# Macaron block with 4-bit feed-forward weights and attention, 2048 tokens

A Trainium2 kernel in raw Bass, and a series of changes to it. Each change is traced through the code, then its result is given.

The kernel runs a feed-forward phase, attention over two sequences of 1024 tokens, and a second feed-forward phase, in rounds of 512 rows. The sync engine loads rows into `xn` or `xn_odd` and stores results to `stream` or `out`; the DVE and Pool normalise the rows, and the PE transposes them into PSUM banks with `turn`. Operands are split into high and low parts by ScalarE and by the DVE or Pool, and each product is three matmul passes. The 4-bit weights are unpacked on the chip, and their scales and zeros come from tables that DMAs assemble in `tab_gu` and `tab_d`. All engines run their own streams, ordered only by hand-written semaphore counts such as `s_ln`, `s_qkvlo`, `s_turn` and `s_tab`.

## The inputs

The reference program's inputs, by name, type and shape:

~~~text
L0_attn_x: float32 [2, 1024, 512]
L0_attn_Wqkv: float32 [512, 384]
L0_attn_bqkv: float32 [384]
L0_attn_Wo: float32 [128, 512]
L0_attn_bo: float32 [512]
L0_ffn_gate_qweight: int32 [64, 1376]
L0_ffn_gate_scales: float32 [4, 1376]
L0_ffn_gate_qzeros: int32 [4, 172]
L0_ffn_gate_g_idx: int32 [512]
L0_ffn_up_qweight: int32 [64, 1376]
L0_ffn_up_scales: float32 [4, 1376]
L0_ffn_up_qzeros: int32 [4, 172]
L0_ffn_up_g_idx: int32 [512]
L0_ffn_down_qweight: int32 [172, 512]
L0_ffn_down_scales: float32 [10, 512]
L0_ffn_down_qzeros: int32 [10, 64]
L0_ffn_down_g_idx: int32 [1376]
~~~

## The kernel

This version passes the check below. Parts that the changes do not touch are left out, as marked.

~~~python
from contextlib import ExitStack
import numpy as np
import concourse.bass as bass
from concourse import mybir
F32 = mybir.dt.float32
F32R = mybir.dt.float32r
BF16 = mybir.dt.bfloat16
I32 = mybir.dt.int32
ALU = mybir.AluOpType
ACT = mybir.ActivationFunctionType
AX_X = mybir.AxisListType.X
P = 128
TOKENS, HID, INTER = 2048, 512, 1376
PACK, BITS, GROUP = 8, 4, 128
ROWS = 512
ROUNDS = TOKENS // ROWS
RT = ROWS // P
KT = HID // P
NT = -(-INTER // P)
GK, GD = HID // GROUP, INTER // GROUP
HEAD = HID // 4
SEQ = 1024
QT = SEQ // P
EPS = 1e-5
SCALE = float(np.float32(1.0) / np.sqrt(np.float32(HEAD)))
PASSES = ((0, 0), (0, 1), (1, 0))
UNITS = 3 * NT
QSLOTS = 6
ITEM_QKV = UNITS
ITEM_O = UNITS + KT
ITEM_FFN = (0, UNITS + KT + 1)
Z_ROW = 32
FOLD = 64
D_TILES = 6
D_COLS = D_TILES * P
D_FROM = INTER - D_COLS
def width(i):
    return min(P, INTER - i * P)
def macaron(nc, x, w_qkv, b_qkv, w_o, b_o, packed, scales, zeros, g_idx, ident, shifts, groups, out):
    ctx = ExitStack()
    with ctx:
        at = [-(-nc.sbuf_base // 64) * 64]
        def place(name, shape, dtype, offset=None):
            size = int(np.prod(shape[1:])) * (2 if dtype == BF16 else 4)
            t = nc.alloc_sbuf_tensor_at(name, shape, dtype, offset=at[0] if offset is None else offset)
            if offset is None:
                at[0] += -(-size // 32) * 32
            return t
# ... lines 49 to 61 left out
        tab_gu = place("tab_gu", [P, INTER], BF16)
        tab_d = place("tab_d", [P, HID], BF16)
        oh_gu = place("oh_gu", [P, HID], BF16)
        oh_d = place("oh_d", [P, D_COLS], BF16)
# ... lines 66 to 79 left out
        def scratch(name, shape, dtype):
            t = place(name, shape, dtype, free[0])
            free[0] += -(-int(np.prod(shape[1:])) * (2 if dtype == BF16 else 4) // 32) * 32
            return t
        SC = GK * INTER // P
        ZP = 16
        ZC = GK * INTER // PACK // ZP
        SP_D, SC_D = 8 * GD, HID // 8
        ZP_D, ZC_D = 4 * GD, HID // PACK // 4
        cuts = []
        for kind, n_p, n_c, z_p, z_c in (("gu", P, 2 * SC, 2 * ZP, ZC), ("d", SP_D, SC_D, ZP_D, ZC_D)):
            cuts.append((
                scratch(f"sc_{kind}", [P, n_c], F32)[0:n_p, :],
                scratch(f"rest_{kind}", [P, n_c], F32)[0:n_p, :],
# ... lines 94 to 101 left out
        def place_over(name, shape, dtype):
            t = place(name, shape, dtype, over[0])
            over[0] += int(np.prod(shape[1:])) * 4
            return t
# ... lines 106 to 109 left out
        kT = place_over("kT", [P, 2, SEQ], F32R)
        vt = place_over("vt", [P, ROWS], F32)
        v = place_over("v", [P, 2, QT, HEAD], F32R)
        pr = place_over("pr", [P, 2, SEQ], F32)
        pT = place_over("pT", [P, 2, 2, QT, 2 * P], F32R)
        oT = place_over("oT", [P, 2, 2, 2 * P], F32R)
        xT_odd = place_over("xT_odd", [P, 2, KT, ROWS], F32R)
        osb = place_over("osb", [P, 2, HID], F32)
        mx = place_over("mx", [P, QT], F32)
# ... lines 119 to 122 left out
        def x_rows(t):
            return xn_odd if isinstance(t, int) and t in (5, 7) else xn
        def x_turned(t):
            return xT_odd if isinstance(t, int) and t in (5, 7) else xT
        XN_LOADS = {6: 5, 7: 2, 8: 6}
        ps = ctx.enter_context(nc.psum_tensor("ps", [P, 8, 512], F32))
        TURN_BANK = (2, 3, 0, 1)
        Z_BANK, S_BANK, DOWN_BANK = 2, 3, 4
        def turn_bank(t, k):
            return 4 + k if isinstance(t, int) and t == 0 else TURN_BANK[k]
        PT_BANK, PV_BANK, OUT_BANK, VT_BANK = 2, 0, 1, 3
        V_BANK, Q_BANK, K_BANK = 4, 5, 6
        stream = nc.dram_tensor("stream", [2 * TOKENS, HID], F32, kind="Internal").ap()
        def sem(name):
            return ctx.enter_context(nc.semaphore(name))
        d_small, d_cut_gu, d_cut_d, d_idx_gu, d_idx_d, d_xn, d_xn_odd, d_bqkv, d_wo, d_bo = (
            sem(n) for n in ("d_small", "d_cut_gu", "d_cut_d", "d_idx_gu", "d_idx_d", "d_xn", "d_xn_odd", "d_bqkv", "d_wo", "d_bo"))
        d_q = [sem(f"d_q{n}") for n in range(QSLOTS)]
        d_tab = [sem(f"d_tab{n}") for n in range(4)]
        d_wf = [sem(f"d_wf{n}") for n in range(2)]
        d_x0 = [sem(f"d_x0{n}") for n in range(RT)]
        d_res = [sem(f"d_res{n}") for n in range(RT)]
        d_st = [sem(f"d_st{n}") for n in range(RT)]
        s_gate, s_up, s_down, s_turn, s_sz = (sem(n) for n in ("s_gate", "s_up", "s_down", "s_turn", "s_sz"))
        s_qkv, s_vturn, s_score, s_pturn, s_pv, s_proj = (
            sem(n) for n in ("s_qkv", "s_vturn", "s_score", "s_pturn", "s_pv", "s_proj"))
        s_silu, s_hhi, s_xhi, s_whi, s_qkvhi, s_exp, s_phi, s_ohi, s_out = (
            sem(n) for n in ("s_silu", "s_hhi", "s_xhi", "s_whi", "s_qkvhi", "s_exp", "s_phi", "s_ohi", "s_out"))
        s_h, s_hlo, s_xlo, s_sum, s_bn, s_var, s_ln, s_int, s_unp, s_wf, s_tab, s_oh = (
            sem(n) for n in ("s_h", "s_hlo", "s_xlo", "s_sum", "s_bn", "s_var", "s_ln", "s_int", "s_unp", "s_wf", "s_tab", "s_oh"))
        s_qkvlo, s_max, s_nmx, s_plo, s_olo, s_rinv, s_last = (
            sem(n) for n in ("s_qkvlo", "s_max", "s_nmx", "s_plo", "s_olo", "s_rinv", "s_last"))
        s_cst, s_cut, s_ohd, s_rstd, s_wlo, s_xb, s_att = (
            sem(n) for n in ("s_cst", "s_cut", "s_ohd", "s_rstd", "s_wlo", "s_xb", "s_att"))
        def by_dve(b, j):
            return b == 1 and j >= QT - 2
        def out_bank(b, j):
            return DOWN_BANK + j % 2 if by_dve(b, j) else OUT_BANK
        def f32(ap):
            return ap.bitcast(F32)
        def unit(u):
            return u % 3, u // 3
        def unit_view(u, flat):
            m, i = unit(u)
            if m == 2:
                return flat[0:width(i), :]
            return flat.rearrange("p (k c) -> p k c", k=KT)[:, :, 0:width(i)]
        def unit_weights(u, half):
            m, i = unit(u)
            if m == 2:
                return wd[0:width(i), i, half, :]
            return wgu[:, i, half, m, :, 0:width(i)]
        q_count = [0] * QSLOTS
        q_ready = {}
        for n in range(2 * UNITS):
            q_count[n % QSLOTS] += 16 * (1 if n % 3 == 2 else KT)
            q_ready[n] = q_count[n % QSLOTS]
        src_of = (x, stream[TOKENS:2 * TOKENS, :])
        dst_of = (stream[0:TOKENS, :], out)
        def row_tiles(dram, first):
            return dram[bass.ds(first, ROWS), :].rearrange("(r p) c -> p r c", p=P)
        def flat(ap, n_cols):
            return ap.rearrange("g n -> (g n)").rearrange("(p c) -> p c", c=n_cols)
        def table(eng, m, at_row=0):
            if m == 2:
                (_, _, _, parts, _, _, zb), dst, g, done = cuts[1], tab_d, GD, d_tab[3 if at_row else 2]
            else:
                (_, _, _, parts, _, _, zb), dst, g, done, at_row = cuts[0], tab_gu, GK, d_tab[m], FOLD * m
                parts, zb = parts[:, :, m * SC:(m + 1) * SC], zb[m * ZP:(m + 1) * ZP, :, :]
            for j in range(3):
                eng.dma_start(dst[at_row + j * g:at_row + (j + 1) * g, :], parts[:, j, :]).then_inc(done, 16)
            row = at_row + Z_ROW
            eng.dma_start(dst[row:row + g, :], zb.rearrange("p c j -> p (c j)")).then_inc(done, 16)
        def maker(eng, semaphore):
            made = [0]
            def step(*instructions):
                for make in instructions:
                    make().then_inc(semaphore, 1)
                    made[0] += 1
                eng.wait_ge(semaphore, made[0])
            return step
        CUT_STEPS, ZERO_STEPS = 5, PACK + 1
        def cut_scales(eng, step, sc, rest, rest2, parts, zq, zi, zb):
            step(lambda: eng.tensor_copy(parts[:, 0, :], sc))
            step(lambda: eng.tensor_tensor(out=rest, in0=sc, in1=parts[:, 0, :], op=ALU.subtract))
            step(lambda: eng.tensor_copy(parts[:, 1, :], rest))
            step(lambda: eng.tensor_tensor(out=rest2, in0=rest, in1=parts[:, 1, :], op=ALU.subtract))
            step(lambda: eng.tensor_copy(parts[:, 2, :], rest2))
        def unpack_zeros(eng, step, sc, rest, rest2, parts, zq, zi, zb):
            step(*(lambda j=j: eng.tensor_scalar(zi[:, :, j], zq, BITS * j, 15, ALU.logical_shift_right, ALU.bitwise_and)
                   for j in range(PACK)))
            step(lambda: eng.tensor_scalar(zb.rearrange("p c j -> p (c j)"), zi.rearrange("p c j -> p (c j)"),
                                           1.0, None, ALU.add))
        def clamp_and_compare(eng, step, cols, n_groups, which, dst):
            step(lambda: eng.tensor_scalar(idf[:, cols], idx[:, cols], -float(n_groups), n_groups - 1.0, ALU.max, ALU.min))
            step(lambda: eng.tensor_scalar(dst, idf[:, cols], grp[:, which + 2:which + 3], None, ALU.is_equal))
        def one_hot(eng, step, cols, which, dst):
            step(lambda: eng.scalar_tensor_tensor(out=dst, in0=idf[:, cols], scalar=grp[:, which:which + 1], in1=dst,
                                                  op0=ALU.is_equal, op1=ALU.add))
        GU_COLS, DOWN_COLS = slice(0, HID), slice(HID, HID + D_COLS)
        block = ctx.enter_context(nc.Block())
        @block.sync
        def _(sp):
            def load_round(dram, first, t):
                odd = x_rows(t) is xn_odd
                sp.wait_ge(s_turn, KT * (t - (1 if odd or t in (6, 8) else 0)) if isinstance(t, int) else KT * t)
                sp.dma_start(x_rows(t)[:, :, :], row_tiles(dram, first)).then_inc(d_xn_odd if odd else d_xn, 16)
            def load_residual(dram, first, t, slots=range(RT)):
                for r in slots:
                    row = first + r * P
                    sp.wait_ge(d_st[r], 16 * t)
                    sp.dma_start(xres[:, r, :], dram[bass.ds(row, P), :]).then_inc(d_res[r], 16)
            def load_units(phase, units):
                for u in units:
                    n = UNITS * phase + u
                    m, i = unit(u)
                    s = n % QSLOTS
                    if u >= QSLOTS:
                        sp.wait_ge(s_int, n - QSLOTS + 1)
                    kt = range(1) if m == 2 else range(KT)
                    for k in kt:
                        if m == 2:
                            rows = packed[2][i * 16:i * 16 + width(i) // PACK, :]
                            dst = unit_view(u, qs[:, s, :, :].rearrange("p k c -> p (k c)"))
                        else:
                            rows = packed[m][k * 16:(k + 1) * 16, i * P:i * P + width(i)]
                            dst = qs[:, s, k, 0:width(i)]
                        n_rows, n_cols = rows.shape
                        src = rows.rearrange("r (o c) -> r o c", o=1).to_broadcast([n_rows, PACK, n_cols])
                        sp.dma_start(dst, src).then_inc(d_q[s], 16)
            def store_round(dram, first, f):
                for r in range(RT):
                    row = first + r * P
                    count = RT * f + r + 1
                    if not isinstance(count, int):
                        count = sp.to_reg(count)
                        sp.wait_ge(s_tab, 5)
                    sp.wait_ge(s_sum, count)
                    sp.dma_start(dram[bass.ds(row, P), :], xres[:, r, :]).then_inc(d_st[r], 16)
            (sc_gu, _, _, parts_gu, zq_gu, _, zb_gu), (sc_d, _, _, parts_d, zq_d, _, zb_d) = cuts
            for m in range(2):
                sp.dma_start(sc_gu[:, m * SC:(m + 1) * SC], flat(scales[m], SC)).then_inc(d_cut_gu, 16)
            for m in range(2):
                sp.dma_start(zq_gu[m * ZP:(m + 1) * ZP, :], flat(zeros[m], ZC)).then_inc(d_cut_gu, 16)
            sp.dma_start(sc_d, flat(scales[2], SC_D)).then_inc(d_cut_d, 16)
            sp.dma_start(zq_d, flat(zeros[2], ZC_D)).then_inc(d_cut_d, 16)
            sp.dma_start(grp[:, :], groups).then_inc(d_small, 16)
            sp.dma_start(shift[:, :], shifts).then_inc(d_small, 16)
            sp.dma_start(idt[:, :], ident).then_inc(d_small, 16)
            load_units(0, [0])
            sp.wait_ge(s_tab, CUT_STEPS + ZERO_STEPS)
            table(sp, 1)
            load_units(0, [1, 2])
            sp.wait_ge(s_cut, CUT_STEPS)
            sp.wait_ge(s_tab, CUT_STEPS + 2 * ZERO_STEPS)
            table(sp, 2)
            load_units(0, [3])
            table(sp, 2, FOLD)
            def ffn(phase):
                src, dst = (x, stream[TOKENS:2 * TOKENS, :])[phase], (stream[0:TOKENS, :], out)[phase]
                t0, f0 = 8 * phase, 4 * phase
                load_round(src, ROWS, t0 + 1)
                if phase == 0:
                    for r in range(RT):
                        sp.dma_start(xres[:, r, :], src[r * P:(r + 1) * P, :]).then_inc(d_res[r], 16)
                    load_units(0, range(4, UNITS))
                else:
                    load_residual(src, 0, t0)
                    load_units(1, range(QSLOTS, UNITS))
                store_round(dst, 0, f0)
                with sp.Fori(0, ROUNDS - 2) as before:
                    c = before + 1
                    load_round(src, ROWS * (c + 1), t0 + c + 1)
                    load_residual(src, ROWS * c, t0 + c)
                    store_round(dst, ROWS * c, f0 + c)
                c = ROUNDS - 1
                if phase == 0:
                    load_round(stream, 0, t0 + ROUNDS)
                load_residual(src, ROWS * c, t0 + c)
                if phase == 0:
                    for k in range(KT):
                        item = ITEM_QKV + k
                        sp.wait_ge(s_wlo, item - 1)
                        sp.dma_start(wf[:, item % 2, 0:3 * HEAD], w_qkv[k * P:(k + 1) * P, :]).then_inc(d_wf[item % 2], 16)
                    sp.wait_ge(s_up, NT * c + 4)
                    load_round(stream, ROWS, 5)
                    sp.wait_ge(s_up, NT * c + 6)
                    sp.wait_ge(s_wlo, ITEM_O - 1)
                    sp.dma_start(wf[:, ITEM_O % 2, :], w_o).then_inc(d_wo, 16)
                    sp.dma_start(bo[:, :], b_o.rearrange("(o n) -> o n", o=1).to_broadcast([P, HID])).then_inc(d_bo, 16)
                store_round(dst, ROWS * c, f0 + c)
            ffn(0)
            for b in range(2):
                t = 4 + 2 * b
                base = 2 * ROWS * b
                if b == 0:
                    load_round(stream, base + 2 * ROWS, t + 2)
                load_residual(stream, base, t)
                if b == 0:
                    load_round(stream, base + 3 * ROWS, t + 3)
                else:
                    sp.wait_ge(s_qkv, 3 * ROUNDS)
                    load_units(1, range(QSLOTS))
                def store(j):
                    if by_dve(b, j):
                        sp.wait_ge(s_last, j - QT + 3)
                    else:
                        sp.wait_ge(s_att, QT * b + j + 1)
                    row = TOKENS + base + j * P
                    sp.dma_start(stream[row:row + P, :], xres[:, j % RT, :]).then_inc(d_st[j % RT], 16)
                store(0)
                for j in range(1, RT):
                    store(j)
                    load_residual(stream, base + ROWS, t + 1, [j - 1])
                load_residual(stream, base + ROWS, t + 1, [RT - 1])
                if b == 0:
                    load_round(stream, TOKENS, t + 4)
                for j in range(RT, QT):
                    store(j)
# ... lines 342 to 345 left out
        def _(pe):
            def product(bank_ap, lhs, rhs, first, last):
                for n, (a, b) in enumerate(PASSES):
                    mm = pe.matmul(bank_ap, lhs(a), rhs(b), start=first and n == 0, stop=last and n == 2)
                return mm
            def turn(t, kts):
                for k in kts:
                    for r in range(RT):
                        mm = pe.transpose(ps[:, turn_bank(t, k), r * P:(r + 1) * P], x_rows(t)[:, r, k * P:(k + 1) * P],
                                          idt[:, :])
                    mm.then_inc(s_turn, 1)
            def gate_up(i, m, pair, kts=range(KT), by_tile=False):
                w = width(i)
                for k in kts:
                    if by_tile:
                        pe.wait_ge(s_xlo, k + 1)
                    mm = product(ps[0:w, 2 * pair + m, :], lambda h: wgu[:, i, h, m, k, 0:w], lambda h: xT[:, h, k, :],
                                 k == 0, k == KT - 1)
                if k == KT - 1:
                    mm.then_inc((s_gate, s_up)[m], 1)
            def down(i, n):
                w = width(i)
                pe.wait_ge(s_hlo, n + 1)
                for r in range(RT):
                    mm = product(ps[:, DOWN_BANK + r, :], lambda h: hT[0:w, i % 2, h, r * P:(r + 1) * P],
                                 lambda h: wd[0:w, i, h, :], i == 0, i == NT - 1)
                mm.then_inc(s_down, 1)
            def scales_zeros(phase, u):
                if u >= UNITS:
                    return
                m, i = unit(u)
                w = width(i)
                if u:
                    if phase == 0 and u in (2, 3 * D_TILES + 2):
                        if u == 2:
                            pe.wait_ge(s_oh, 4)
                        pe.wait_ge(d_tab[2 if u == 2 else 3], 64)
                    pe.wait_ge(s_wf, UNITS * phase + u)
                g = (GK, GK, GD)[m]
                row = FOLD if m == 1 or (m == 2 and i >= D_TILES) else 0
                for rows, bank in ((slice(row + Z_ROW, row + Z_ROW + g), Z_BANK), (slice(row, row + 3 * g), S_BANK)):
                    if m == 2:
                        col = i * P - (D_FROM if row else 0)
                        mm = pe.matmul(ps[0:w, bank, :], oh_d[rows, col:col + w], tab_d[rows, :], start=True, stop=True)
                    else:
                        for k in range(KT):
                            mm = pe.matmul(ps[:, bank, k * P:k * P + w], oh_gu[rows, k * P:(k + 1) * P],
                                           tab_gu[rows, i * P:i * P + w], start=True, stop=True)
                mm.then_inc(s_sz, 1)
            def ffn_round(phase, c, dequant, turn_next):
                f, t, item = 4 * phase + c, 8 * phase + c, ITEM_FFN[phase]
                if dequant and phase == 0:
                    pe.wait_ge(d_tab[1], 64)
                    scales_zeros(phase, 1)
                else:
                    pe.wait_ge(s_xlo, KT * (t + 1))
                for i in range(NT):
                    n = NT * f + i
                    pair = 0 if dequant else i % 2
                    if dequant:
                        pe.wait_ge(s_wlo, item + 3 * i + 1)
                        if i:
                            pe.wait_ge(s_h, n)
                    elif i >= 2:
                        pe.wait_ge(s_h, n - 1)
                    if dequant and i == 0:
                        for m in range(2):
                            if m:
                                pe.wait_ge(s_wlo, item + 2)
                            for half in range(2):
                                gate_up(0, m, pair, (2 * half, 2 * half + 1), by_tile=phase == 0 and m == 0)
                                scales_zeros(phase, 2 + 2 * m + half)
                        continue
                    gate_up(i, 0, pair)
# ... lines 420 to 429 left out
                    if i == 1:
                        if not dequant:
                            pe.wait_ge(s_sum, RT * f)
                        elif phase:
                            pe.wait_ge(s_last, 2)
                    if dequant:
# ... lines 436 to 454 left out
            def qkv_product(a, j, bank):
                src = x_turned(4 + a)
                for k in range(KT):
                    if j == 2:
                        pe.wait_ge(s_xlo, KT * (4 + a) + k + 1)
                    mm = product(ps[:, bank, :], lambda h: wq[:, h, k, j * HEAD:(j + 1) * HEAD], lambda h: src[:, h, k, :],
                                 k == 0, k == KT - 1)
                mm.then_inc(s_qkv, 1)
            def qkv(a):
                t = 4 + a
                if a == 0:
                    pe.wait_ge(s_ln, RT * (t + 2))
                    pe.wait_ge(s_xlo, KT * (t + 1))
                    turn(t + 1, range(KT))
                    pe.wait_ge(s_sum, RT * ROUNDS - 3)
                    pe.wait_ge(s_wlo, ITEM_O)
                if a % 2:
                    pe.wait_ge(s_qkvhi, 4 * (a - 1) + 1)
                if a != 2:
                    qkv_product(a, 2, V_BANK)
                if a:
                    pe.wait_ge(s_ln, RT * (t + 2))
                    turn(t + 1, (0, 1))
                else:
                    pe.wait_ge(s_sum, RT * ROUNDS)
                if a % 2:
                    pe.wait_ge(s_qkvlo, 3 * (a - 1) + 1)
                qkv_product(a, 0, Q_BANK)
                if a % 2:
                    pe.wait_ge(s_qkvlo, 3 * (a - 1) + 2)
                qkv_product(a, 1, K_BANK)
                if a:
                    turn(t + 1, (2, 3))
                pe.wait_ge(s_qkvhi, 4 * a + 1)
                pe.wait_ge(s_xlo, KT * (t + 1) + 2)
                for r in range(RT):
                    mm = pe.transpose(ps[:, VT_BANK, r * P:(r + 1) * P], vt[:, r * P:(r + 1) * P], idt[:, :])
                mm.then_inc(s_vturn, 1)
            def score(b, j):
                m = QT * b + j
                if j >= 2:
                    pe.wait_ge(s_exp, m - 1)
                for half in range(2):
                    mm = product(ps[:, 4 + 2 * (j % 2) + half, :], lambda h: qT[:, h, j * P:(j + 1) * P],
                                 lambda h: kT[:, h, half * 512:(half + 1) * 512], True, True)
                mm.then_inc(s_score, 1)
            def turn_p(b, j):
                m = QT * b + j
                pe.wait_ge(s_exp, m + 1)
                for half in range(2):
                    if j:
                        pe.wait_ge(s_plo, 2 * m + half - 1)
                    for k in range(4):
                        c = half * 4 + k
                        mm = pe.transpose(ps[:, PT_BANK + half, k * P:(k + 1) * P], pr[:, j % 2, c * P:(c + 1) * P], idt[:, :])
                    mm.then_inc(s_pturn, 1)
            def pv(b, g):
                pe.wait_ge(s_plo, 2 * QT * b + 4 * g + 4)
                if g:
                    pe.wait_ge(s_olo, 4 * b + g)
                for c in range(QT):
                    mm = product(ps[:, PV_BANK, 0:2 * P], lambda h: v[:, h, c, :], lambda h: pT[:, g % 2, h, c, :],
                                 c == 0, c == QT - 1)
                mm.then_inc(s_pv, 1)
            def project(b, j):
                g = j // 2
                pe.wait_ge(s_olo, 4 * b + g + 1)
                if j and not by_dve(b, j):
                    pe.wait_ge(s_out, QT * b + j)
                product(ps[:, out_bank(b, j), :], lambda h: oT[:, g % 2, h, (j % 2) * P:(j % 2 + 1) * P],
                        lambda h: wo[:, h, :], True, True).then_inc(s_proj, 1)
            pe.wait_ge(d_tab[0], 64)
            pe.wait_ge(s_oh, 3)
            scales_zeros(0, 0)
# ... lines 529 to 534 left out
            for b in range(2):
                qkv(2 * b)
                qkv(2 * b + 1)
                pe.wait_ge(s_qkvlo, 3 * (2 * b + 1) + 2)
                score(b, 0)
                score(b, 1)
                pe.wait_ge(s_qkvlo, 3 * (2 * b + 2))
                pe.wait_ge(s_xlo, KT * (7 + 2 * b))
                for g in range(QT // 2):
# ... lines 544 to 553 left out
                    if g:
                        project(b, 2 * g - 1)
                    if b and g == 3:
                        pe.wait_ge(s_plo, 4 * QT)
                        scales_zeros(1, 0)
# ... lines 559 to 574 left out
        def _(act):
            def x_hi(t, kts=range(KT)):
                for k in kts:
                    act.wait_ge(s_turn, KT * t + k + 1)
                    act.activation(x_turned(t)[:, 0, k, :], ps[:, turn_bank(t, k), :], ACT.Copy).then_inc(s_xhi, 1)
            def w_hi(phase, u):
                if u >= UNITS:
                    return
                item = ITEM_FFN[phase] + u
                act.wait_ge(s_wf, UNITS * phase + u + 1)
                act.activation(unit_weights(u, 0), unit_view(u, wf[:, item % 2, :]), ACT.Copy).then_inc(s_whi, 1)
# ... lines 586 to 616 left out
            for m, dst, n, src, d_idx in (
# ... lines 618 to 620 left out
                    (2, idx[FOLD:P, HID:HID + D_COLS], D_COLS, g_idx[2][D_FROM:INTER], d_idx_d)):
                act.dma_start(dst, src.rearrange("(o n) -> o n", o=1).to_broadcast([FOLD, n])).then_inc(d_idx, 16)
            act.wait_ge(s_tab, CUT_STEPS + ZERO_STEPS)
            table(act, 0)
            act.dma_start(bqkv[:, :], b_qkv.rearrange("(j p) -> p j", p=P), allow_slow_non_contiguous=True).then_inc(d_bqkv, 16)
# ... lines 626 to 633 left out
            def p_hi(b, j):
                m, g = QT * b + j, j // 2
                for half in range(2):
                    act.wait_ge(s_pturn, 2 * m + half + 1)
                    if g >= 2 and j % 2 == 0 and half == 0:
                        act.wait_ge(s_pv, 4 * b + g - 1)
                    act.activation(pT[:, g % 2, 0, 4 * half:4 * half + 4, (j % 2) * P:(j % 2 + 1) * P],
                                   ps[:, PT_BANK + half, :].rearrange("p (k c) -> p k c", k=4), ACT.Copy).then_inc(s_phi, 1)
            def exp(b, j):
                m = QT * b + j
                act.wait_ge(s_nmx, m + 1)
                if j >= 2:
                    act.wait_ge(s_pturn, 2 * m - 2)
                act.activation(pr[:, j % 2, :], ps[:, 4 + 2 * (j % 2):6 + 2 * (j % 2), :].rearrange("p a c -> p (a c)"), ACT.Exp,
                               bias=nmx[:, j:j + 1], scale=SCALE, accum_out=sums[:, j:j + 1]).then_inc(s_exp, 1)
            def scaled(b, j):
                m = QT * b + j
                act.wait_ge(s_rinv, m + 1)
                act.wait_ge(s_proj, m + 1)
                if m >= 2:
                    act.wait_ge(s_att, m - 1)
                act.activation(osb[:, j % 2, :], ps[:, OUT_BANK, :], ACT.Copy, scale=rinv[:, j:j + 1]).then_inc(s_out, 1)
            def v_bias(a):
                act.wait_ge(s_qkv, 3 * a + 1)
                act.activation(vt[:, :], ps[:, V_BANK, :], ACT.Identity, bias=bqkv[:, 2:3]).then_inc(s_qkvhi, 1)
# ... lines 659 to 707 left out
        def _(dve):
            def ln_stats(t, tiles, n_load=None):
                if n_load is not None:
                    dve.wait_ge(d_xn_odd if x_rows(t) is xn_odd else d_xn, 16 * n_load)
                for r in tiles:
                    if isinstance(t, int) and t == 0:
                        dve.wait_ge(d_x0[r], 16)
                    dve.bn_stats(stats[:, r, :], x_rows(t)[:, r, :]).then_inc(s_bn, 1)
            def ln_var(t):
                dve.wait_ge(s_bn, RT * (t + 1))
                dve.memset(spare[:, :], 0.0)
                for r in range(RT):
                    aggr = dve.bn_aggr(mv[:, r, :], stats[:, r, :])
                aggr.then_inc(s_var, 1)
                dve.wait_ge(s_var, 2 * t + 1)
                dve.tensor_scalar(rstd[:, :], mv[:, :, 1], EPS, None, ALU.add).then_inc(s_var, 1)
            def ln_apply(t, tiles):
                dve.wait_ge(s_rstd, t + 1)
                for r in tiles:
                    dve.tensor_scalar(x_rows(t)[:, r, :], x_rows(t)[:, r, :], mv[:, r, 0:1], rstd[:, r:r + 1],
                                      ALU.subtract, ALU.mult).then_inc(s_ln, 1)
            def x_lo(t, kts=range(KT)):
                dst = x_turned(t)
                for k in kts:
                    dve.wait_ge(s_xhi, KT * t + k + 1)
                    dve.tensor_tensor(out=dst[:, 1, k, :], in0=ps[:, turn_bank(t, k), :], in1=f32(dst[:, 0, k, :]),
                                      op=ALU.subtract).then_inc(s_xlo, 1)
            def unpack(phase, u):
                if u >= UNITS:
                    return
                n = UNITS * phase + u
                s = n % QSLOTS
                dve.wait_ge(d_q[s], q_ready[n])
                flat = unit_view(u, qs[:, s, :, :].rearrange("p k c -> p (k c)"))
                dve.tensor_scalar(flat, flat, shift[0:flat.shape[0], 0:1], 15, ALU.logical_shift_right,
                                  ALU.bitwise_and).then_inc(s_unp, 1)
# ... lines 744 to 758 left out
            def ffn_round(phase, c, dequant, turn_next, last_of_first=False):
# ... lines 760 to 764 left out
                for i in range(NT):
# ... lines 766 to 777 left out
                    if turn_next:
# ... lines 779 to 782 left out
                        if i in (5, 6):
                            ln_apply(t + 1, (2 * i - 10, 2 * i - 9))
                    if last_of_first:
                        if i in (7, 8):
                            ln_stats(5, (2 * i - 14, 2 * i - 13), 1 if i == 7 else None)
                        if i == 9:
                            ln_var(5)
                        if i == 10:
                            ln_apply(5, range(RT))
                    dve.wait_ge(s_hhi, n + 1)
                    dve.tensor_tensor(out=hT[0:w, i % 2, 1, :], in0=hs[0:w, i % 2, :], in1=f32(hT[0:w, i % 2, 0, :]),
# ... lines 794 to 803 left out
            dve.wait_ge(d_cut_gu, 64)
            tables = maker(dve, s_tab)
            cut_scales(dve, tables, *cuts[0])
            unpack_zeros(dve, tables, *cuts[0])
            ln_stats(0, range(RT))
            ln_var(0)
            dve.wait_ge(d_small, 48)
            dve.wait_ge(d_idx_gu, 32)
            compare = maker(dve, s_oh)
            clamp_and_compare(dve, compare, GU_COLS, GK, 0, oh_gu[:, :])
            one_hot(dve, compare, GU_COLS, 0, oh_gu[:, :])
            dve.wait_ge(d_cut_d, 32)
            unpack_zeros(dve, tables, *cuts[1])
            ln_apply(0, range(RT))
            unpack(0, 0)
            dequantise(0, 0)
# ... lines 820 to 824 left out
            def maximum(b, j):
                m = QT * b + j
                dve.wait_ge(s_score, m + 1)
                dve.reduce_max(mx[:, j:j + 1], ps[:, 4 + 2 * (j % 2):6 + 2 * (j % 2), :].rearrange("p a c -> p (a c)"), AX_X)\
                    .then_inc(s_max, 1)
                dve.wait_ge(s_max, m + 1)
                dve.tensor_scalar(nmx[:, j:j + 1], mx[:, j:j + 1], -SCALE, None, ALU.mult).then_inc(s_nmx, 1)
            def p_lo(b, j):
                m, g = QT * b + j, j // 2
                for half in range(2):
                    dve.wait_ge(s_phi, 2 * m + half + 1)
                    at_ = (slice(4 * half, 4 * half + 4), slice((j % 2) * P, (j % 2 + 1) * P))
                    dve.tensor_tensor(out=pT[:, g % 2, 1, at_[0], at_[1]],
                                      in0=ps[:, PT_BANK + half, :].rearrange("p (k c) -> p k c", k=4),
                                      in1=f32(pT[:, g % 2, 0, at_[0], at_[1]]), op=ALU.subtract).then_inc(s_plo, 1)
            def inverse(b, j):
                dve.wait_ge(s_exp, QT * b + j + 1)
                dve.reciprocal(rinv[:, j:j + 1], sums[:, j:j + 1]).then_inc(s_rinv, 1)
            def total(b, j):
                m = QT * b + j
                dve.wait_ge(s_rinv, m + 1)
                dve.wait_ge(s_proj, m + 1)
                dve.wait_ge(s_xb, m + 1)
                dve.scalar_tensor_tensor(out=xres[:, j % RT, :], in0=ps[:, out_bank(b, j), :], scalar=rinv[:, j:j + 1],
                                         in1=xres[:, j % RT, :], op0=ALU.mult, op1=ALU.add).then_inc(s_last, 1)
            def qk_lo(a, j, dst, bank):
                dve.wait_ge(s_qkvhi, 4 * a + j + 2)
                cols = slice(a % 2 * ROWS, (a % 2 + 1) * ROWS)
                dve.scalar_tensor_tensor(out=dst[:, 1, cols], in0=ps[:, bank, :], scalar=bqkv[:, j:j + 1],
                                         in1=f32(dst[:, 0, cols]), op0=ALU.add, op1=ALU.subtract).then_inc(s_qkvlo, 1)
            for b in range(2):
                for half in range(2):
                    a = 2 * b + half
                    t = 6 + a if a < 3 else None
                    x_lo(5 + a, (0, 1) if a else range(KT))
                    qk_lo(a, 0, qT, Q_BANK)
                    if t:
                        ln_stats(t, range(RT), XN_LOADS[t])
                    qk_lo(a, 1, kT, K_BANK)
                    if a:
                        x_lo(5 + a, (2, 3))
                    dve.wait_ge(s_qkvhi, 4 * a + 4)
                    rows_ = slice(4 * half, 4 * half + 4)
                    dve.tensor_tensor(out=v[:, 1, rows_, :].rearrange("p c d -> p (c d)"), in0=ps[:, VT_BANK, :],
                                      in1=f32(v[:, 0, rows_, :]).rearrange("p c d -> p (c d)"), op=ALU.subtract)\
                        .then_inc(s_qkvlo, 1)
                    if t and half == 0:
                        ln_var(t)
                        ln_apply(t, range(RT))
                maximum(b, 0)
                maximum(b, 1)
                for g in range(QT // 2):
                    p_lo(b, 2 * g)
                    if g < 3:
                        maximum(b, 2 * g + 2)
                    p_lo(b, 2 * g + 1)
                    inverse(b, 2 * g)
                    inverse(b, 2 * g + 1)
                    if g < 3:
                        maximum(b, 2 * g + 3)
                    if t and g == 1:
                        ln_var(t)
                    if b and g == 3:
                        unpack(1, 0)
                        dequantise(1, 0)
                    dve.wait_ge(s_ohi, 4 * b + g + 1)
                    dve.tensor_tensor(out=oT[:, g % 2, 1, :], in0=ps[:, PV_BANK, 0:2 * P], in1=f32(oT[:, g % 2, 0, :]),
                                      op=ALU.subtract).then_inc(s_olo, 1)
                    if t and g == 2:
                        ln_apply(t, range(RT))
                if b:
                    dequantise(1, 1)
# ... lines 897 to 903 left out
        def _(pool):
            def deviation(t):
                pool.wait_ge(s_var, 2 * (t + 1))
                pool.tensor_tensor(out=rstd[:, :], in0=rstd[:, :], in1=mhalf[:, :], op=ALU.pow).then_inc(s_rstd, 1)
            def w_lo(phase, u):
                if u >= UNITS:
                    return
                item = ITEM_FFN[phase] + u
                pool.wait_ge(s_whi, item + 1)
                pool.tensor_tensor(out=unit_weights(u, 1), in0=unit_view(u, wf[:, item % 2, :]),
                                   in1=f32(unit_weights(u, 0)), op=ALU.subtract).then_inc(s_wlo, 1)
            pool.memset(mhalf[:, :], -0.5).then_inc(s_cst, 1)
            pool.wait_ge(s_cst, 1)
            pool.wait_ge(d_cut_d, 32)
            cut_scales(pool, maker(pool, s_cut), *cuts[1])
            deviation(0)
            pool.wait_ge(d_small, 48)
            pool.wait_ge(d_idx_d, 32)
            clamp_and_compare(pool, maker(pool, s_ohd), DOWN_COLS, GD, 1, oh_d[:, :])
            def ffn(phase):
                for u in range(UNITS):
                    if u == 16:
                        deviation(8 * phase + 1)
                    w_lo(phase, u)
                with pool.Fori(1, ROUNDS - 1) as c:
                    deviation(8 * phase + 1 + c)
# ... lines 930 to 939 left out
            def add_bias(b, tiles):
                for j in tiles:
                    r = j % RT
                    pool.wait_ge(d_res[r], 16 * (5 + 2 * b + j // RT))
                    pool.tensor_tensor(out=xres[:, r, :], in0=xres[:, r, :], in1=bo[:, :], op=ALU.add).then_inc(s_xb, 1)
            def total(b, j):
                pool.wait_ge(s_out, QT * b + j + 1)
                pool.tensor_tensor(out=xres[:, j % RT, :], in0=xres[:, j % RT, :], in1=osb[:, j % 2, :], op=ALU.add)\
                    .then_inc(s_att, 1)
# ... lines 949 to 960 left out
def kernel(**inputs):
# ... lines 962 to 965 left out
    def take(name, a):
        a = np.ascontiguousarray(a)
        arrays[name] = a
        return nc.dram_tensor(name, a.shape, mybir.dt.from_np(a.dtype), kind="ExternalInput").ap()
# ... lines 970 to 975 left out
    out = nc.dram_tensor("out_0", (TOKENS, HID), F32, kind="ExternalOutput").ap()
# ... lines 977 to 984 left out
~~~

## The check

Each version is built for the chip and then run in the instruction-level simulator with its race detector on. The run must end, and the outputs must be finite and agree with the reference within bounds. A version can fail by a data race (a PSUM bank conflict among them), a semaphore race, a deadlock, NaN or inf, wrong values, a read of memory that it has not written, or a refusal by the build. The simulator fills memory that was never written with NaN and refuses most reads of bytes that still belong to an earlier tile.

## Change 1, to the kernel above

~~~diff
--- before.py
+++ after.py
@@ -306,6 +306,7 @@
                         sp.dma_start(wf[:, item % 2, 0:3 * HEAD], w_qkv[k * P:(k + 1) * P, :]).then_inc(d_wf[item % 2], 16)
                     sp.wait_ge(s_up, NT * c + 4)
                     load_round(stream, ROWS, 5)
+                    load_round(stream, 2 * ROWS, 6)
                     sp.wait_ge(s_up, NT * c + 6)
                     sp.wait_ge(s_wlo, ITEM_O - 1)
                     sp.dma_start(wf[:, ITEM_O % 2, :], w_o).then_inc(d_wo, 16)
@@ -315,8 +316,6 @@
             for b in range(2):
                 t = 4 + 2 * b
                 base = 2 * ROWS * b
-                if b == 0:
-                    load_round(stream, base + 2 * ROWS, t + 2)
                 load_residual(stream, base, t)
                 if b == 0:
                     load_round(stream, base + 3 * ROWS, t + 3)
@@ -473,15 +472,13 @@
                 if a != 2:
                     qkv_product(a, 2, V_BANK)
                 if a:
+                    if a % 2:
+                        pe.wait_ge(s_qkvlo, 3 * a)
                     pe.wait_ge(s_ln, RT * (t + 2))
                     turn(t + 1, (0, 1))
                 else:
                     pe.wait_ge(s_sum, RT * ROUNDS)
-                if a % 2:
-                    pe.wait_ge(s_qkvlo, 3 * (a - 1) + 1)
                 qkv_product(a, 0, Q_BANK)
-                if a % 2:
-                    pe.wait_ge(s_qkvlo, 3 * (a - 1) + 2)
                 qkv_product(a, 1, K_BANK)
                 if a:
                     turn(t + 1, (2, 3))
@@ -857,8 +854,13 @@
                     a = 2 * b + half
                     t = 6 + a if a < 3 else None
                     x_lo(5 + a, (0, 1) if a else range(KT))
+                    if t and half == 0:
+                        ln_stats(t, range(RT), XN_LOADS[t])
+                        ln_var(t)
                     qk_lo(a, 0, qT, Q_BANK)
-                    if t:
+                    if t and half == 0:
+                        ln_apply(t, range(RT))
+                    elif t:
                         ln_stats(t, range(RT), XN_LOADS[t])
                     qk_lo(a, 1, kT, K_BANK)
                     if a:
@@ -868,9 +870,6 @@
                     dve.tensor_tensor(out=v[:, 1, rows_, :].rearrange("p c d -> p (c d)"), in0=ps[:, VT_BANK, :],
                                       in1=f32(v[:, 0, rows_, :]).rearrange("p c d -> p (c d)"), op=ALU.subtract)\
                         .then_inc(s_qkvlo, 1)
-                    if t and half == 0:
-                        ln_var(t)
-                        ln_apply(t, range(RT))
                 maximum(b, 0)
                 maximum(b, 1)
                 for g in range(QT // 2):
~~~

The change issues the `load_round` for round 6 before the `w_o` load, merges the two odd-`a` waits on `s_qkvlo` into one ahead of `turn`, and moves the DVE's `ln_stats`, `ln_var` and `ln_apply` earlier for `half == 0`. Two things are to be checked: whether bank `VT_BANK` is fully read before `turn` rewrites it, and whether the earlier load into `xn` follows its last reader.

`TURN_BANK` puts k = 1 in bank 3, which is also `VT_BANK`. For a = 0 the PE transposes `vt` into that bank, and the DVE's subtraction into `v[:, 1, rows_, :]` reads it and raises `s_qkvlo` to 3, after the two `qk_lo` calls. `ln_apply(6)` now stands ahead of that subtraction, but `pe.wait_ge(s_qkvlo, 3 * a)` asks 3 at a = 1 and 9 at a = 3, so `turn` follows the read. The same counts cover the reads of `Q_BANK` and `K_BANK`. At a = 2, `s_ln` at 32 needs `ln_apply(7)`, which is issued at `g == 2`, behind the a = 1 subtraction on a strict FIFO queue.

The moved `load_round` takes its wait from t alone: `s_turn` at 4 * 5 = 20. Rounds 0 to 4 give four increments each, so `turn(4)`, the last reader of `xn`, is complete; round 5 lives in `xn_odd`. The preceding `load_residual` waited on `d_st[r]` at 48, so `stream` rows 1024 to 1535 have landed. One call left and one came, so this load still brings `d_xn` to 80.

Verdict: it passes the check.

Result: the version passed the check.

## Change 2, to the kernel above

~~~diff
--- before.py
+++ after.py
@@ -857,8 +857,13 @@
                     a = 2 * b + half
                     t = 6 + a if a < 3 else None
                     x_lo(5 + a, (0, 1) if a else range(KT))
+                    if t and half == 0:
+                        ln_stats(t, range(RT), XN_LOADS[t])
+                        ln_var(t)
                     qk_lo(a, 0, qT, Q_BANK)
-                    if t:
+                    if t and half == 0:
+                        ln_apply(t, range(RT))
+                    elif t:
                         ln_stats(t, range(RT), XN_LOADS[t])
                     qk_lo(a, 1, kT, K_BANK)
                     if a:
~~~

The change adds `ln_stats` and `ln_var` before the first `qk_lo` and `ln_apply` after it for `half == 0`, and keeps the later `ln_var` and `ln_apply`. Two things are to be checked: whether each round's rows in `xn` are normalised exactly once before `turn` reads them, and whether the counts on `s_var`, `s_rstd` and `s_ln` match what their waiters expect.

For a = 0, t is 6, and the DVE now runs `ln_var(6)`, `qk_lo` for Q, `ln_apply(6)`, `qk_lo` for K, the subtraction into `v`, then `ln_var(6)` and `ln_apply(6)` again. Round 6 of `xn` is normalised twice in place. The second pair takes `s_var` from 14 to 16 and `s_ln` from 28 to 32, the counts that `deviation(7)` and `turn(7)` await, and `s_rstd` at 7 is already met.

An earlier step breaks first. `ln_apply` reads `mv[:, r, 0:1]`, and the second `bn_aggr` writes `mv[:, r, :]`. Between them the DVE waits on `s_qkvhi` at 3 and 4, whose PE work precedes the PE's wait on `s_ln` at 28, and on `s_bn` at 28, met long before. What it last heard of itself is `s_rstd` at 7, covering only the first `ln_var`. The write of `mv` races with those reads.

The second `ln_apply` stands behind this `bn_aggr`. `turn(6)` can also reach bank 3 unordered against the subtraction, but the V product's twelve matmuls stand before it on the PE.

Verdict: it fails with a data race.

Result: the version failed with a data race.

~~~text
RaceCondition: Single-core race (core 0)
WRITE(mv_68) without proper synchronization with prior op READ(mv_68) which is DVE instruction #350, but this WRITE is only synchronized with DVE instructions through #348.
Prior Instruction I-6008 : DVE TensorScalarPtr wait:S[s_rstd]>=7 out=[dt.float32@xn_52_set:[[2048, 128], [1, 512]]] in=[dt.float32@xn_52_set:[[2048, 128], [1, 512]], dt.float32@mv_68_set:[[8, 128], [1, 1]], dt.float32@rstd_69_set:[[4, 128], [1, 1]]] op0=AluOpType.subtract reverse0=False op1=AluOpType.mult reverse1=False apply_transpose=False is_tensor_scalar_addr=False is_scalar_tensor_tensor=False is_tensor_tensor_scan=False negate_second_output=False  update:S[s_ln]++1
Current Instruction I-6018 : DVE BNStatsAggregate out=[dt.float32@mv_68_set:[[8, 128], [1, 2]]] in=[dt.float32@stats_67_set:[[24, 128], [1, 6]]] 
~~~

## Change 3, to the kernel above

~~~diff
--- before.py
+++ after.py
@@ -270,7 +270,7 @@
             sp.dma_start(shift[:, :], shifts).then_inc(d_small, 16)
             sp.dma_start(idt[:, :], ident).then_inc(d_small, 16)
             load_units(0, [0])
-            sp.wait_ge(s_tab, CUT_STEPS + ZERO_STEPS)
+            sp.wait_ge(s_tab, CUT_STEPS)
             table(sp, 1)
             load_units(0, [1, 2])
             sp.wait_ge(s_cut, CUT_STEPS)
~~~

The change lowers the sync engine's wait on `s_tab` before `table(sp, 1)` from `CUT_STEPS + ZERO_STEPS` to `CUT_STEPS`. Two things are to be checked: whether the up half of `zb_gu` is written before the DMA into `tab_gu` reads it, and whether `parts_gu` is complete at the `s_tab` count now awaited.

The DVE counts `s_tab` through `tables`. `cut_scales` on `cuts[0]` makes five increments, and `unpack_zeros` makes nine: eight shifts into `zi`, then the `ALU.add` of 1.0 that writes `zb`. `zb_gu` is therefore complete only at 5 + 9 = 14. `table(sp, 1)` ends with a DMA of `zb[m * ZP:(m + 1) * ZP, :, :]`, partitions 16 to 31 of `zb_gu`, into `tab_gu` rows 96 to 99. With the wait at `CUT_STEPS`, which is 5, the sync engine issues that DMA while all nine steps of `unpack_zeros` may still be ahead. The next wait on `s_tab`, for 23, stands behind the whole of `table(sp, 1)` and cannot hold it back. The read of `zb_gu` races with the DVE's write, and the zero rows of the up table can hold whatever was in that memory.

`parts_gu` is sound at this count. Its three slices are written by steps 1, 3 and 5 of `cut_scales`, so a count of 5 covers all three DMAs that read `parts[:, j, :]`. The fault lies in the fourth DMA alone.

Verdict: it fails with a data race.

Result: the version failed with a data race.

~~~text
RaceCondition: Single-core race (core 0)
READ(zb_gu_80) without proper synchronization with prior op WRITE(zb_gu_80) which is DVE instruction #14, but this READ is only synchronized with DVE instructions through #5. The current op is SDMA packets on HWDGE queue of SP (qSPDynamicHW) engines 0,1,2,3 (#16 on engine 0).
Prior Instruction I-5322 : DVE TensorScalarPtr wait:S[s_tab]>=13 out=[dt.bfloat16@zb_gu_80_set:[[344, 32], [1, 344]]] in=[dt.int32@zi_gu_79_set:[[344, 32], [1, 344]], 1] op0=AluOpType.add reverse0=False op1=AluOpType.bypass reverse1=False apply_transpose=False is_tensor_scalar_addr=False is_scalar_tensor_tensor=False is_tensor_tensor_scan=False negate_second_output=False  update:S[s_tab]++1
[cut]
~~~

## Change 4, to the kernel above

~~~diff
--- before.py
+++ after.py
@@ -477,11 +477,7 @@
                     turn(t + 1, (0, 1))
                 else:
                     pe.wait_ge(s_sum, RT * ROUNDS)
-                if a % 2:
-                    pe.wait_ge(s_qkvlo, 3 * (a - 1) + 1)
                 qkv_product(a, 0, Q_BANK)
-                if a % 2:
-                    pe.wait_ge(s_qkvlo, 3 * (a - 1) + 2)
                 qkv_product(a, 1, K_BANK)
                 if a:
                     turn(t + 1, (2, 3))
~~~

The change removes the two odd-`a` waits on `s_qkvlo` that stood before the Q and K products in `qkv`. Two things are to be checked: whether the `s_ln` wait before `turn` orders both `qk_lo` reads of `Q_BANK` and `K_BANK` ahead of the products, and whether ScalarE's reads of those banks are also finished by then.

At a = 1, t is 5, and `pe.wait_ge(s_ln, RT * (t + 2))` asks 28. Rounds 0 to 5 supply 24, so the rest come from `ln_apply(6)`. For `half == 0` the DVE issues `qk_lo(a, 0, qT, Q_BANK)`, `qk_lo(a, 1, kT, K_BANK)`, the subtraction from `VT_BANK`, and only then `ln_var(t)` and `ln_apply(t)`. VectorE's queue is strict FIFO, so 28 comes after both bank reads. At a = 3 the wait is 36, completed by `ln_apply(8)`, which stands behind both a = 2 calls of `qk_lo`. The removed counts, 1 and 2, then 7 and 8, are already reached when `turn` starts.

`qk_lo` first waits for `s_qkvhi` at `4 * a + j + 2`: 2 and 3 at a = 0, 10 and 11 at a = 2. Count `4 * a + 1` is `v_bias`; the next two announce the high halves that `f32(dst[:, 0, cols])` reads. ScalarE's work on those banks is thus finished before the DVE reads them, and `s_ln` carries that to the PE. Both products overwrite banks that no engine still reads.

Verdict: it passes the check.

Result: the version passed the check.
